# Moving the pooled clean-up and store of the counted features into the following feature, and respacing the row sums and buffer refills

A Trainium2 kernel in raw Bass, reviewed for correctness before it was run.

## The reference

~~~python
import numpy as np
import jax
import jax.numpy as jnp
def _softmax(x, axis=-1):
    return jax.nn.softmax(x, axis=axis)
def _gelu(x):
    return jax.nn.gelu(x, approximate=True)
def _silu(x):
    return jax.nn.silu(x)
def _sigmoid(x):
    return jax.nn.sigmoid(x)
def _layernorm(x, axis=-1, eps=1e-05):
    m = jnp.mean(x, axis=axis, keepdims=True)
    v = jnp.var(x, axis=axis, keepdims=True)
    return (x - m) / jnp.sqrt(v + eps)
def _scatter_add(tgt, idx, src, axis=0):
    return tgt.at[idx].add(src)
def _segment_sum(src, seg, n):
    return jax.ops.segment_sum(src, seg, n)
kernel_name = 'mk_rec_standalone_d1_rec_r8_12985b'
def setup_inputs(seed: int=0):
    np.random.seed(seed)
    _w = jnp.asarray
    def _rec_inputs():
        import jax
        import jax.numpy as jnp
        _rk = jax.random.key(seed)
        r_ids = jax.random.randint(jax.random.fold_in(_rk, 1), (512, 32, 20), 0, 12500, jnp.int32)
        r_lengths = jax.random.randint(jax.random.fold_in(_rk, 2), (512, 32), 0, 21, jnp.int32)
        return (r_ids, r_lengths)
    r_ids, r_lengths = _rec_inputs()
    def _L0_rec_setup():
        import jax, jax.numpy as jnp
        import numpy as np
        B, F, V, L, E = (512, 32, 12500, 20, 64)
        key = jax.random.key(seed)
        k1, k2, k3 = jax.random.split(key, 3)
        ids = jax.random.randint(k1, (B, F, L), 0, V, dtype=jnp.int64)
        lengths = jax.random.randint(k2, (B, F), 0, L + 1, dtype=jnp.int64)
        tables = jax.random.normal(k3, (F, V, E), dtype=jnp.float32) * 0.02
        return {'ids': ids, 'lengths': lengths, 'tables': tables}
    _L0_rec_all = _L0_rec_setup()
    _L0_rec_in = {k: v for k, v in _L0_rec_all.items() if k in ('tables',)}
    del _L0_rec_all
    return {'r_ids': r_ids, 'r_lengths': r_lengths, 'L0_rec_tables': _L0_rec_in['tables']}
def reference(r_ids, r_lengths, L0_rec_tables):
    import jax
    import jax.numpy as jnp
    def _L0_rec_ref(ids, lengths, tables):
        import jax, jax.numpy as jnp
        import numpy as np
        B, F, V, L, E = (512, 32, 12500, 20, 64)
        F_, V_, E_ = tables.shape
        Bq, _, L_ = ids.shape
        flat = tables.reshape(F_ * V_, E_)
        offs = jnp.arange(F_, dtype=ids.dtype)[None, :, None] * V_
        emb = flat[ids + offs]
        mask = (jnp.arange(L_) < lengths[..., None]).astype(emb.dtype)
        pooled = jnp.einsum('bfle,bfl->bfe', emb, mask)
        out = pooled.reshape(Bq, F_ * E_)
        return jnp.nan_to_num(out)
    y = _L0_rec_ref(r_ids, r_lengths, L0_rec_tables)
    return y
_drawn_inputs = setup_inputs
def setup_inputs(seed=0):
    import zlib
    import numpy as np
    out = dict(_drawn_inputs(seed))
    spreads = {}
    factors = {}
    for name, (base, spread) in spreads.items():
        noise = np.random.default_rng([zlib.crc32(name.encode()), seed]).standard_normal(out[name].shape)
        drawn = base * np.exp(spread * noise) if base else spread * noise
        out[name] = jnp.asarray(drawn.astype(out[name].dtype))
    for name, factor in factors.items():
        out[name] = (out[name] * factor).astype(out[name].dtype)
    return out
~~~

## The kernel before

This version passed the check below.

~~~python
from contextlib import ExitStack
import concourse.bass as bass
from concourse import mybir
P = 128
M = 15
TRIO = 3
GROUP = 2 * TRIO
SETS = 3
PARTS = 3
CHUNKS = 7
PER_CHUNK = 6
LAG = 3
SLOW = 2
BUFFERS = 4
FIFTH = (0, 2, 1, 3, 4)
UP = (True, True, False, False, True)
BUFFER = (0, 1, 0, 2, 3)
SLOTS = len(BUFFER)
BEGIN = 2
EARLY = 1
NEXT = ((2, 0), (1, 1), (0, 1), (3, 1), (4, 1))
SKIP = 1 << 22
DMA_SCRATCH = 15 * 1024
FMAX = 3.4028234663852886e38
MAGIC = 12582912.0
ALU = mybir.AluOpType
ACT = mybir.ActivationFunctionType
F32 = mybir.dt.float32
F16 = mybir.dt.float16
BF16 = mybir.dt.bfloat16
I32 = mybir.dt.int32
U8 = mybir.dt.uint8
AX_X = mybir.AxisListType.X
def geometry(B, V):
    J = -(-V // P)
    HALF = B // 2
    return J, HALF, 1 + CHUNKS * PER_CHUNK
def build_embedding_bag(nc, ids, lengths, tables, lookup_ids, lookup_lengths, lookup_place, ramps, triangle,
                        out_counted, out_gathered):
    B, F, L = ids.shape
    _, V, E = tables.shape
    J, HALF, GROUPS = geometry(B, V)
    G = F - M
    BLOCKS = B // P
    TILES = BLOCKS * G
    RANKS = TILES * P
    RECORD = L + 1
    WIDE = J * TRIO
    JC = J // CHUNKS
    CE = JC * E
    PADDED = GROUPS * GROUP
    N = M * 2 * GROUPS
    FULL, EXTRA = TILES // SLOTS, TILES % SLOTS
    TAKES = [FULL + (1 if k < EXTRA else 0) for k in range(SLOTS)]
    by_fifth = sorted(range(SLOTS), key=lambda k: FIFTH[k])
    FIRST = [sum(TAKES[m] for m in by_fifth[:FIFTH[k]]) for k in range(SLOTS)]
    COLUMN = [sum(TAKES[:k]) for k in range(SLOTS)]
    assert 0 < EXTRA and EXTRA >= EARLY and M - 2 <= FULL <= M and J % CHUNKS == 0 and PADDED >= HALF
    assert TRIO * L <= 64 and WIDE <= 512 and HALF == 2 * P and 2 * PARTS * E <= 512
    assert (M - 1) * V + J * P <= F * V and F * V + SKIP < 1 << 24
    table_rows = tables.rearrange("f v e -> (f v) e")
    sorted_records = nc.dram_tensor("sorted_records", (RANKS, RECORD), I32, kind="Internal").ap()
    counted_rows = out_counted.rearrange("(m p) n -> p m n", p=P)
    with ExitStack() as ctx:
        def sb(name, shape, dt):
            return ctx.enter_context(nc.sbuf_tensor(name, shape, dt))
        def psum(name, shape, dt):
            return ctx.enter_context(nc.psum_tensor(name, shape, dt))
        def sem(name):
            return ctx.enter_context(nc.semaphore(name))
        counts = [sb(f"counts{h}", [P, J, PADDED], BF16) for h in range(2)]
        table = sb("table", [P, PARTS, J * E], F32)
        onehot_p = sb("onehot_p", [P, PER_CHUNK // 2 + 1, P, 2], BF16)
        onehot_j = sb("onehot_j", [P, PER_CHUNK + 1, WIDE], BF16)
        ramp = sb("ramp", [P, 2 * P + WIDE], F16)
        place = sb("place", [P, 2], F32)
        p_of = sb("p_of", [P, N], U8)
        p_now = sb("p_now", [P, 2, GROUPS], F16)
        j_of = sb("j_of", [P, N], F16)
        pooled = sb("pooled", [P, BLOCKS * E], F32)
        row_now = sb("row_now", [P, BUFFERS, RECORD], I32)
        rows = sb("rows", [P, BUFFERS, L * E], F32)
        summed = sb("summed", [P, SLOTS * E], F32)
        place_summed = sb("place_summed", [P, SLOTS], I32)
        gathered = sb("gathered", [P, SLOTS * E], F32)
        place_now = sb("place_now", [P, SLOTS], I32)
        depth = sb("depth", [P, TILES], I32)
        arrival = sb("arrival", [P, TILES], I32)
        zero = sb("zero", [P, 1], F32)
        is_nan = sb("is_nan", [P, max(BLOCKS, SLOTS) * E], U8)
        rank = summed[:].bitcast(I32)[:, 0:TILES]
        FIRST_COLUMNS = slice(0, 2 * GROUPS)
        OTHER_COLUMNS = slice(2 * GROUPS, N)
        scratch = counts[1][:].rearrange("p a b -> p (a b)").bitcast(I32)
        at = [0]
        def piece(n, dt=I32):
            at[0] += n
            v = scratch[:, at[0] - n:at[0]]
            return v if dt == I32 else v.bitcast(dt)
        look_id, look_len = piece(N), piece(N)
        work_a, work_b = piece(N, F32), piece(N, F32)
        id_tile = piece(TILES * L).rearrange("p (k n) -> p k n", k=BLOCKS)
        len_tile = piece(TILES)
        first_row = piece(G * L).rearrange("p (f l) -> p f l", l=L)
        position = piece(G * L).rearrange("p (f l) -> p f l", l=L)
        masked = piece(G * L).rearrange("p (f l) -> p f l", l=L)
        value = piece(L + 1)
        last_rank = piece(TILES)
        length = piece(TILES, F32)
        has = piece((L + 1) * TILES, F32)
        until = piece((L + 1) * TILES, F32)
        before = piece(L + 1, F32)
        shift = piece(L + 1, F32)
        below = piece(L + 1, F32)
        rank_f, depth_f, arrival_f = piece(TILES, F32), piece(TILES, F32), piece(TILES, F32)
        halves = piece(P + L + 1).bitcast(F16)
        tri, has_sum, before_h = halves[:, 0:2 * P], halves[:, 2 * P:2 * P + L + 1], halves[:, 2 * P + L + 1:2 * (P + L + 1)]
        record_words = rows[:].rearrange("p s n -> p (s n)").bitcast(I32)[:, (BUFFERS * L * E - TILES * RECORD):]
        records = record_words.rearrange("p (t w) -> p t w", w=RECORD)
        pairs = [psum(f"pairs{s}", [P, 2, 512], F32) for s in range(SETS)]
        sums = [psum(f"sums{h}", [P, 512], F32) for h in range(2)]
        ramps_in = sem("ramps_in")
        first_lookups_in = sem("first_lookups_in")
        other_lookups_in = sem("other_lookups_in")
        gather_ids_in = sem("gather_ids_in")
        iotas_done = sem("iotas_done")
        prepared = sem("prepared")
        table_in = [sem(f"table_in{c}") for c in range(CHUNKS)]
        table_landed = sem("table_landed")
        rest_done = sem("rest_done")
        parts_ready = sem("parts_ready")
        table_used = sem("table_used")
        onehots_ready = sem("onehots_ready")
        counted = sem("counted")
        counts_saved = sem("counts_saved")
        sums_done = sem("sums_done")
        sums_read = sem("sums_read")
        p_now_ready = sem("p_now_ready")
        clean_step = sem("clean_step")
        waited = sem("waited")
        pooled_ready = sem("pooled_ready")
        pooled_stored = sem("pooled_stored")
        pooled_free = sem("pooled_free")
        lengths_in = sem("lengths_in")
        length_counts = sem("length_counts")
        ranked = sem("ranked")
        records_ready = sem("records_ready")
        records_out = sem("records_out")
        rows_zeroed = sem("rows_zeroed")
        records_gone = sem("records_gone")
        first_rows_in = sem("first_rows_in")
        depths_ready = sem("depths_ready")
        buffer_zeroed = [sem(f"buffer_zeroed{s}") for s in range(SLOTS)]
        row_now_in = [sem(f"row_now_in{s}") for s in range(SLOTS)]
        gathered_free = sem("gathered_free")
        fill_begun = sem("fill_begun")
        rows_in = [sem(f"rows_in{s}") for s in range(SLOTS)]
        added = sem("added")
        gathered_ready = sem("gathered_ready")
        gathered_stored = sem("gathered_stored")
        def group(f, h, c, i):
            return f * (2 * GROUPS) + c * PER_CHUNK + (h * GROUPS + i + 1)
        def buffer_p(i):
            return (0, 0) if i < 0 else (1 + i // 2, i % 2)
        def pair(h, i):
            return pairs[(h + i + 1) % SETS]
        def tile(b, k):
            return FIRST[k] + b if UP[k] else FIRST[k] + TAKES[k] - 1 - b
        def first_in_buffer(k):
            return BUFFER.index(BUFFER[k]) == k
        def known(n, below):
            return isinstance(n, int) and n < below
        block = ctx.enter_context(nc.Block())
        @block.sync
        def _(sp):
            sp.dma_start(look_id[:, FIRST_COLUMNS], lookup_ids[:, FIRST_COLUMNS]).then_inc(first_lookups_in, 16)
            sp.dma_start(look_len[:, FIRST_COLUMNS], lookup_lengths[:, FIRST_COLUMNS]).then_inc(first_lookups_in, 16)
            sp.dma_start(place[:], lookup_place).then_inc(ramps_in, 16)
            sp.dma_start(ramp[:], ramps).then_inc(ramps_in, 16)
            sp.dma_start(look_id[:, OTHER_COLUMNS], lookup_ids[:, OTHER_COLUMNS]).then_inc(other_lookups_in, 16)
            sp.dma_start(look_len[:, OTHER_COLUMNS], lookup_lengths[:, OTHER_COLUMNS]).then_inc(other_lookups_in, 16)
            sp.sem_inc(pooled_free, 1)
            def load(f, c):
                src = table_rows[bass.ds(f * V, J * P), :].rearrange("(p j) e -> p (j e)", j=J)
                sp.dma_start(table[:, 0, c * CE:(c + 1) * CE], src[:, c * CE:(c + 1) * CE]).then_inc(table_in[c], 16)
            def report(f, c):
                sp.wait_ge(table_in[c], f * 16 + 16)
                sp.sem_inc(table_landed, 1)
            def store(f):
                sp.wait_ge(pooled_ready, f + 1)
                sp.dma_start(counted_rows[:, :, bass.ds(f * E, E)],
                             pooled[:].rearrange("p (m e) -> p m e", e=E)).then_inc(pooled_stored, 16)
                sp.wait_ge(pooled_stored, f * 16 + 16)
                sp.sem_inc(pooled_free, 1)
            for c in range(CHUNKS):
                load(0, c)
            for c in range(CHUNKS):
                report(0, c)
            with sp.Fori(1, M) as f:
                for c in range(CHUNKS):
                    if c < CHUNKS - 1:
                        sp.wait_ge(table_used, (f - 1) * (CHUNKS - 1) + (c + 1))
                    else:
                        sp.wait_ge(sums_done, 2 * f)
                    load(f, c)
                    if c:
                        report(f, c - 1)
                report(f, CHUNKS - 1)
                store(f - 1)
            store(M - 1)
        @block.gpsimd
        def _(pool):
            for out, pattern, base, by in (
                (value, [[1, L + 1]], 0, 0),
                (first_row, [[V, G], [0, L]], M * V, 0),
                (position, [[0, G], [1, L]], 0, 0),
                (records[:, :, L], [[P, TILES]], 0, 1),
            ) + tuple(
                (last_rank[:, COLUMN[k]:COLUMN[k] + TAKES[k]], [[P if UP[k] else -P, TAKES[k]]], tile(0, k) * P + P - 1, 0)
                for k in range(SLOTS)
            ):
                nc.gpsimd.iota(out, pattern=pattern, base=base, channel_multiplier=by).then_inc(iotas_done, 1)
            last_row = pool.to_reg(F * V - 1)
            pool.sem_inc(gathered_free, 1)
            room = BUFFERS * L * E - TILES * RECORD
            all_rows = rows[:].rearrange("p s n -> p (s n)")
            nc.gpsimd.memset(all_rows[:, 0:room], 0.0).then_inc(rows_zeroed, 1)
            pool.wait_ge(records_ready, 1)
            for t in range(TILES):
                nc.gpsimd.indirect_dma_start(
                    out=sorted_records, out_offset=bass.IndirectOffsetOnAxis(ap=rank[:, t:t + 1], axis=0),
                    in_=records[:, t, :], in_offset=None).then_inc(records_out, 16)
            pool.wait_ge(records_out, 16 * TILES)
            for k in range(SLOTS):
                if first_in_buffer(k):
                    nc.gpsimd.dma_start(row_now[:, BUFFER[k], :],
                                        sorted_records[tile(0, k) * P:(tile(0, k) + 1) * P, :]).then_inc(first_rows_in, 16)
            nc.gpsimd.memset(record_words, 0).then_inc(records_gone, 1)
            pool.wait_ge(records_gone, 1)
            pool.wait_ge(rows_zeroed, 1)
            for k in range(SLOTS):
                if first_in_buffer(k):
                    pool.sem_inc(buffer_zeroed[k], 1)
            pool.wait_ge(depths_ready, 1)
            pool.wait_ge(first_rows_in, 16 * BUFFERS)
            def gather(b, k):
                pool.wait_ge(buffer_zeroed[k], b + 1)
                refills = b if first_in_buffer(k) else b + 1
                if not known(refills, 1):
                    pool.wait_ge(row_now_in[k], refills * 16)
                pool.sem_inc(fill_begun, 1)
                n = pool.value_load(depth[0:1, bass.ds(b + COLUMN[k], 1)], min_val=1, max_val=L)
                with ExitStack() as deeper:
                    for l in range(L):
                        if l:
                            deeper.enter_context(pool.If(n > l))
                        nc.gpsimd.indirect_dma_start(
                            out=rows[:, BUFFER[k], l * E:(l + 1) * E], out_offset=None, in_=table_rows,
                            in_offset=bass.IndirectOffsetOnAxis(ap=row_now[:, BUFFER[k], l:l + 1], axis=0),
                            bounds_check=last_row, oob_is_err=False).then_inc(rows_in[k], 16)
            def put(b, slots):
                pool.wait_ge(gathered_ready, b + 1)
                pool.sem_inc(fill_begun, 1)
                for k in range(slots):
                    nc.gpsimd.indirect_dma_start(
                        out=out_gathered, out_offset=bass.IndirectOffsetOnAxis(ap=place_now[:, k:k + 1], axis=0),
                        in_=gathered[:, k * E:(k + 1) * E], in_offset=None).then_inc(gathered_stored, 16)
            def free_gathered(b):
                pool.wait_ge(gathered_stored, (b + 1) * (16 * SLOTS))
                pool.sem_inc(gathered_free, 1)
            def batch(b, slots, first=False):
                for k in range(slots):
                    if k == 2 and not first:
                        put(b - 1, SLOTS)
                    if k == 4 and not first:
                        free_gathered(b - 1)
                    gather(b, k)
                if not first and slots < 3:
                    put(b - 1, SLOTS)
                if not first and slots < SLOTS:
                    free_gathered(b - 1)
            batch(0, SLOTS, first=True)
            with pool.Fori(1, FULL) as b:
                batch(b, SLOTS)
            batch(FULL, EXTRA)
            put(FULL, EXTRA)
            pool.wait_ge(gathered_stored, 16 * TILES)
        @block.scalar
        def _(act):
            act.dma_start(len_tile.rearrange("p (k f) -> p k f", k=BLOCKS),
                          lengths[:, M:F].rearrange("(k p) f -> p k f", p=P)).then_inc(lengths_in, 16)
            act.dma_start(tri, triangle).then_inc(lengths_in, 16)
            act.dma_start(id_tile, ids[:, M:F, :].rearrange("(k p) f l -> p k (f l)", p=P)).then_inc(gather_ids_in, 16)
            def save_counts(f, h, c, i):
                g = PER_CHUNK * c + (i + 1)
                act.wait_ge(counted, group(f, h, c, i) + 1)
                dst = counts[h][:, :, bass.ds(g * GROUP, GROUP)].rearrange("p j (t b) -> p t j b", t=2)
                src = pair(h, i)[:, :, 0:WIDE].rearrange("p t (j b) -> p t j b", b=TRIO)
                nc.scalar.activation(dst, src, ACT.Copy).then_inc(counts_saved, 1)
            def refill(b, k):
                act.wait_ge(added, b * SLOTS + (k + 1))
                n, later = NEXT[k]
                act.dma_start(row_now[:, BUFFER[k], :],
                              sorted_records[bass.ds(tile(b + later, n) * P, P), :]).then_inc(row_now_in[n], 16)
                nc.scalar.activation(rows[:, BUFFER[k], :], zero[:].to_broadcast([P, L * E]),
                                     ACT.Copy).then_inc(buffer_zeroed[n], 1)
            def feature(f):
                for h in range(2):
                    save_counts(f, h, 0, -1)
                    turns = (((0, 2, 2, (1,)), (2, 4, 2, (2,)), (4, CHUNKS, 2, ())),
                             ((0, 1, 2, (3,)), (1, 6, 2, (4,)), (6, CHUNKS, 1, (0,))))[h]
                    if h == 1 and isinstance(f, int) and f == 1:
                        turns = (0, BEGIN + 1, 1, (0,)), (BEGIN + 1, CHUNKS, 1, ())
                    for lo, hi, back, slots in turns:
                        with act.Fori(lo, hi) as c:
                            for i in range(PER_CHUNK):
                                save_counts(f, h, c, i)
                        for k in slots:
                            if not isinstance(f, int) or refilled(f - back, k):
                                refill(f - back, k)
            def refilled(b, k):
                n, later = NEXT[k]
                return 0 <= b < TAKES[k] and b + later < TAKES[n]
            for f in range(2):
                feature(f)
            with act.Fori(2, FULL) as f:
                feature(f)
            for f in range(FULL, M):
                feature(f)
            for b in range(M - 2, FULL + 1):
                for k in range(SLOTS):
                    if (b > M - 2 or k > 0) and refilled(b, k):
                        refill(b, k)
        @block.tensor
        def _(pe):
            def count(f, h, c, i):
                n = group(f, h, c, i)
                pe.wait_ge(onehots_ready, n + 1)
                free = n - (SETS - 2 if h == 0 and c == 0 and i < 1 else SETS - 1)
                if not known(free, 1):
                    pe.wait_ge(counts_saved, free)
                k, x = buffer_p(i)
                for t in range(2):
                    last = nc.tensor.matmul(pair(h, i)[:, t, 0:WIDE], onehot_p[64 * t:64 * t + 64, k, :, x],
                                            onehot_j[64 * t:64 * t + 64, i + 1, :], start=True, stop=True)
                last.then_inc(counted, 1)
            parts = table[:].bitcast(BF16).rearrange("p t (j e x) -> p t j e x", e=E, x=2)
            def multiply(h, j0, j1):
                for j in range(j0, j1):
                    for k in range(HALF // P):
                        last = nc.tensor.matmul(sums[h][:, k * PARTS * E:(k + 1) * PARTS * E],
                                                counts[h][:, j, k * P:(k + 1) * P], parts[:, :, j, :, 1],
                                                start=(j == 0 and k == 0), stop=(j == J - 1), skip_group_check=True)
                if j1 == J:
                    last.then_inc(sums_done, 1)
                elif h == 1 and j1 % JC == 0:
                    last.then_inc(table_used, 1)
            def phase(f, h, with_counts=True, with_products=True):
                if with_counts:
                    count(f, h, 0, -1)
                if with_products:
                    pe.wait_ge(counts_saved, group(f, h, 0, -1))
                    free = 2 * f + (h - 1)
                    if not known(free, 1):
                        pe.wait_ge(sums_read, free)
                for c in range(CHUNKS):
                    for i in range(PER_CHUNK):
                        if with_counts:
                            count(f, h, c, i)
                        if with_products:
                            if h == 1 and i == 0:
                                pe.wait_ge(parts_ready, f * CHUNKS + (c + 1))
                            multiply(1 - h, c * JC + i * JC // PER_CHUNK, c * JC + (i + 1) * JC // PER_CHUNK)
                    if c == 0 and not with_products:
                        rank_lengths()
            def rank_lengths():
                pe.wait_ge(length_counts, 1)
                nc.tensor.matmul(sums[0][:, 0:L + 1], tri[:, 0:P], has_sum, start=True, stop=False)
                nc.tensor.matmul(sums[0][:, 0:L + 1], tri[:, P:2 * P], before_h, start=False, stop=True)
                nc.tensor.matmul(sums[1][:, 0:L + 1], tri[:, P:2 * P], before_h, start=True, stop=True).then_inc(ranked, 1)
            phase(0, 0, with_products=False)
            phase(0, 1)
            with pe.Fori(1, M) as f:
                for h in range(2):
                    phase(f, h)
            phase(M, 0, with_counts=False)
        @block.vector
        def _(dve):
            done = [0]
            def step(ins):
                done[0] += 1
                ins.then_inc(prepared, 1)
                dve.wait_ge(prepared, done[0])
            def rows_of_block(k):
                idx = records[:, k * G:(k + 1) * G, 0:L]
                lens = len_tile[:, k * G:(k + 1) * G].unsqueeze(2).to_broadcast([P, G, L])
                nc.vector.tensor_tensor(masked, position, lens, ALU.is_ge)
                step(nc.vector.tensor_tensor(idx, id_tile[:, k, :].rearrange("p (f l) -> p f l", l=L), first_row, ALU.add))
                step(nc.vector.scalar_tensor_tensor(out=idx, in0=masked, scalar=float(SKIP), in1=idx,
                                                    op0=ALU.mult, op1=ALU.add))
            def by_value(x):
                return x.rearrange("p (v t) -> p v t", t=TILES)
            def over_tiles(x):
                return x.unsqueeze(2).to_broadcast([P, L + 1, TILES])
            def count_lengths():
                step(nc.vector.tensor_scalar(length, len_tile, 0.0, float(L), ALU.max, ALU.min))
                step(nc.vector.tensor_tensor(by_value(has), length.unsqueeze(1).to_broadcast([P, L + 1, TILES]),
                                             over_tiles(value), ALU.is_equal))
                step(nc.vector.tensor_tensor_scan(until, has, has, 0.0, ALU.add, ALU.max))
                ends = by_value(until)[:, :, TILES - 1]
                nc.vector.memset(before[:, 0:1], 0.0)
                step(nc.vector.tensor_copy(before[:, 1:L + 1], ends[:, 0:L]))
                nc.vector.tensor_copy(before_h, before)
                nc.vector.tensor_tensor(has_sum, ends, before, ALU.subtract).then_inc(length_counts, 1)
            def rank_bags():
                dve.wait_ge(ranked, 1)
                step(nc.vector.scalar_tensor_tensor(out=shift, in0=sums[0][:, 0:L + 1], scalar=-1.0, in1=before,
                                                    op0=ALU.add, op1=ALU.subtract))
                nc.vector.tensor_copy(below, sums[1][:, 0:L + 1])
                step(nc.vector.tensor_tensor(by_value(until), by_value(until), over_tiles(shift), ALU.add))
                step(nc.vector.tensor_tensor(until, until, has, ALU.mult))
                step(nc.vector.tensor_reduce(out=rank_f, in_=until.rearrange("p (v t) -> p t v", t=TILES),
                                             axis=AX_X, op=ALU.add))
                nc.vector.tensor_copy(rank, rank_f).then_inc(records_ready, 1)
            def find_depths():
                fits = has[:, 0:TILES * L].rearrange("p (t l) -> p t l", l=L)
                step(nc.vector.tensor_tensor(fits, below[:, 1:L + 1].unsqueeze(1).to_broadcast([P, TILES, L]),
                                             last_rank.unsqueeze(2).to_broadcast([P, TILES, L]), ALU.is_le))
                step(nc.vector.tensor_reduce(out=depth_f, in_=fits, axis=AX_X, op=ALU.add))
                step(nc.vector.tensor_scalar(depth_f, depth_f, 1.0, None, ALU.max))
                for k in range(SLOTS):
                    mine = slice(COLUMN[k], COLUMN[k] + TAKES[k])
                    nc.vector.tensor_tensor_scan(arrival_f[:, mine], depth_f[:, mine], depth_f[:, mine], 0.0, ALU.add, ALU.max)
                step(nc.vector.tensor_copy(depth[:], depth_f))
                step(nc.vector.tensor_scalar(arrival[:], arrival_f, 16.0, None, ALU.mult))
                dve.sem_inc(depths_ready, 1)
            def columns_of_lookups(part):
                a, b = work_a[:, part], work_b[:, part]
                step(nc.vector.tensor_scalar(a, look_id[:, part], 1.0 / J, 0.5 / J - 0.5, ALU.mult, ALU.add))
                step(nc.vector.tensor_scalar(b, a, MAGIC, MAGIC, ALU.add, ALU.subtract))
                nc.vector.tensor_copy(p_of[:, part], b)
                step(nc.vector.scalar_tensor_tensor(out=a, in0=b, scalar=-float(J), in1=look_id[:, part],
                                                    op0=ALU.mult, op1=ALU.add))
                step(nc.vector.tensor_scalar(b, a, float(TRIO), place[:, 1:2], ALU.mult, ALU.add))
                step(nc.vector.scalar_tensor_tensor(out=j_of[:, part], in0=look_len[:, part], scalar=place[:, 0:1], in1=b,
                                                    op0=ALU.is_gt, op1=ALU.mult))
            def between(c):
                if c == 0:
                    dve.wait_ge(iotas_done, 4 + SLOTS)
                    dve.wait_ge(lengths_in, 32)
                    count_lengths()
                elif c <= 2:
                    if c == 1:
                        dve.wait_ge(gather_ids_in, 16)
                    for k in range((c - 1) * BLOCKS // 2, c * BLOCKS // 2):
                        rows_of_block(k)
                elif c == 3:
                    rank_bags()
                elif c == 5:
                    dve.wait_ge(other_lookups_in, 32)
                    columns_of_lookups(OTHER_COLUMNS)
                elif c == 6:
                    find_depths()
            ramp_twice = ramp[:, 0:2 * P].rearrange("p (n x) -> p n x", x=2)
            def onehots(f, h, c, i):
                n = group(f, h, c, i)
                free = n - (PER_CHUNK - 2) if i % 2 == 0 else n - (PER_CHUNK - 1)
                if not known(free, 1):
                    dve.wait_ge(counted, free)
                k, x = buffer_p(i)
                if i < 0:
                    nc.vector.tensor_scalar(onehot_p[:, k, :, x], ramp_twice[:, :, 0], p_of[:, bass.ds(n, 1)], None,
                                            ALU.is_equal)
                elif x == 0:
                    mine = p_now[:, h, bass.ds(c * PER_CHUNK + (i + 1), 2)]
                    nc.vector.tensor_tensor(onehot_p[:, k, :, :], ramp_twice,
                                            mine.unsqueeze(1).to_broadcast([P, P, 2]), ALU.is_equal)
                nc.vector.tensor_scalar(onehot_j[:, i + 1, :], ramp[:, 2 * P:], j_of[:, bass.ds(n, 1)], None,
                                        ALU.is_equal).then_inc(onehots_ready, 1)
            def start_half(f, h):
                nc.vector.tensor_copy(p_now[:, h, :], p_of[:, bass.ds(group(f, h, 0, -1), GROUPS)]).then_inc(p_now_ready, 1)
                onehots(f, h, 0, -1)
                dve.wait_ge(p_now_ready, 2 * f + (h + 1))
                dve.sem_inc(waited, 1)
            def upper_halves(t):
                return table[:, t, :].bitcast(BF16).rearrange("p (n x) -> p n x", x=2)[:, :, 1]
            def cut_rest(f, c, part, parts, k):
                sl = bass.ds(c * CE + part * CE // parts, CE // parts)
                if part == 0:
                    dve.wait_ge(table_landed, f * CHUNKS + c + 1)
                nc.vector.tensor_tensor(table[:, 1, sl], table[:, 0, sl], upper_halves(0)[:, sl],
                                        ALU.subtract).then_inc(rest_done, 1)
            def cut_low(f, c, part, parts, k):
                sl = bass.ds(c * CE + part * CE // parts, CE // parts)
                dve.wait_ge(rest_done, f * (CHUNKS + SLOW) + k + 1)
                cut = nc.vector.tensor_tensor(table[:, 2, sl], table[:, 1, sl], upper_halves(1)[:, sl], ALU.subtract)
                if part == parts - 1:
                    cut.then_inc(parts_ready, 1)
            def nan_to_num(y, x, k):
                w = x.shape[1]
                nc.vector.tensor_tensor(is_nan[:, 0:w], x, x, ALU.not_equal).then_inc(clean_step, 1)
                nc.vector.tensor_scalar(y, x, FMAX, -FMAX, ALU.min, ALU.max).then_inc(clean_step, 1)
                dve.wait_ge(clean_step, k * 2 + 2)
                dve.sem_inc(waited, 1)
                return nc.vector.copy_predicated(y, is_nan[:, 0:w], zero[:].to_broadcast([P, w]))
            def read_sums(f, h):
                dve.wait_ge(sums_done, 2 * f + (h + 1))
                if h == 0:
                    dve.wait_ge(pooled_free, f + 1)
                nc.vector.tensor_reduce(
                    out=pooled[:, 2 * h * E:2 * (h + 1) * E].rearrange("p (k e) -> p k e", e=E),
                    in_=sums[h][:, 0:2 * PARTS * E].rearrange("p (k t e) -> p k e t", t=PARTS, e=E),
                    axis=AX_X, op=ALU.add).then_inc(sums_read, 1)
            def clean_pooled(f, uses):
                dve.wait_ge(sums_read, 2 * f + 3)
                nan_to_num(pooled[:], pooled[:], uses).then_inc(pooled_ready, 1)
            def add_rows(b, k):
                rows_then = dve.value_load(arrival[0:1, bass.ds(b + COLUMN[k], 1)], min_val=16, max_val=16 * L * (FULL + 1))
                dve.wait_ge(rows_in[k], rows_then)
                nc.vector.tensor_reduce(out=summed[:, k * E:(k + 1) * E],
                                        in_=rows[:, BUFFER[k], :].rearrange("p (l e) -> p e l", e=E),
                                        axis=AX_X, op=ALU.add)
                nc.vector.tensor_copy(place_summed[:, k:k + 1], row_now[:, BUFFER[k], L:L + 1]).then_inc(added, 1)
            def clean_gathered(b, slots, uses):
                dve.wait_ge(added, b * SLOTS + slots)
                dve.wait_ge(gathered_free, b + 1)
                nc.vector.tensor_copy(place_now[:, 0:slots], place_summed[:, 0:slots])
                nan_to_num(gathered[:, 0:slots * E], summed[:, 0:slots * E], uses).then_inc(gathered_ready, 1)
            def chunk(f, h, c, *cut):
                for i in range(PER_CHUNK):
                    onehots(f, h, c, i)
                    if cut and i == 1:
                        cut_rest(f, *cut)
                    if cut and i == 4:
                        cut_low(f, *cut)
            def feature(f):
                served = not known(f, 2)
                start_half(f, 0)
                chunk(f, 0, 0)
                if served:
                    add_rows(f - 2, 1)
                with dve.Fori(1, LAG) as c:
                    chunk(f, 0, c)
                read_sums(f - 1, 0)
                if served:
                    add_rows(f - 2, 2)
                with dve.Fori(0, SLOW) as c:
                    chunk(f, 0, c * 2 + LAG, c, 0, 2, c * 2)
                    chunk(f, 0, c * 2 + (LAG + 1), c, 1, 2, c * 2 + 1)
                if served:
                    add_rows(f - 2, 3)
                second_half(f)
            def second_half(f):
                served = not known(f, 2)
                start_half(f, 1)
                very_first = isinstance(f, int) and f == 1
                for lo, hi in ((0, BEGIN), (BEGIN, CHUNKS - SLOW)) if very_first else ((0, CHUNKS - SLOW),):
                    with dve.Fori(lo, hi) as c:
                        chunk(f, 1, c, c + SLOW, 0, 1, c + 2 * SLOW)
                    if very_first and hi == BEGIN:
                        add_rows(0, 0)
                if served:
                    add_rows(f - 2, 4)
                if not known(f, 1):
                    read_sums(f - 1, 1)
                chunk(f, 1, CHUNKS - 2)
                if served:
                    clean_gathered(f - 2, SLOTS, uses_before(f))
                if served:
                    add_rows(f - 1, 0)
                chunk(f, 1, CHUNKS - 1)
                if not known(f, 1):
                    if served:
                        dve.wait_ge(gathered_ready, f - 1)
                    clean_pooled(f - 1, uses_before(f) + 1 if served else 0)
            def uses_before(f):
                return 2 * f - 3
            def first_half_of_all():
                start_half(0, 0)
                for c in range(CHUNKS):
                    if c < LAG:
                        chunk(0, 0, c)
                    else:
                        k = c - LAG
                        chunk(0, 0, c, k // 2, k % 2, 2, k)
                    between(c)
            nc.vector.memset(zero[:], 0.0)
            dve.sem_inc(sums_read, 1)
            dve.wait_ge(ramps_in, 32)
            dve.wait_ge(first_lookups_in, 32)
            columns_of_lookups(FIRST_COLUMNS)
            first_half_of_all()
            second_half(0)
            feature(1)
            with dve.Fori(2, M) as f:
                feature(f)
            uses = uses_before(M)
            for b in range(M - 2, FULL + 1):
                slots = SLOTS if b < FULL else EXTRA
                for k in range(EARLY if b == M - 2 else 0, slots):
                    add_rows(b, k)
                clean_gathered(b, slots, uses)
                uses += 1
            for h in range(2):
                read_sums(M - 1, h)
            clean_pooled(M - 1, uses)
def kernel(r_ids, r_lengths, L0_rec_tables):
    import numpy as np
    import concourse.bacc as bacc
    from concourse.bass_utils import run_bass_kernel_spmd
    ids, lengths, tables = (np.ascontiguousarray(a) for a in (r_ids, r_lengths, L0_rec_tables))
    B, F, L = ids.shape
    _, V, E = tables.shape
    J, HALF, GROUPS = geometry(B, V)
    TILES = B // P * (F - M)
    def by_group(a):
        padded = np.zeros((2, GROUPS * GROUP, M, L), a.dtype)
        padded[:, :HALF] = a.reshape(2, HALF, M, L)
        there = np.zeros((2, 64, M, 2, GROUPS), a.dtype)
        there[:, :TRIO * L] = padded.reshape(2, GROUPS, 2, TRIO, M, L).transpose(2, 3, 5, 4, 0, 1).reshape(
            2, TRIO * L, M, 2, GROUPS)
        return there.reshape(P, M * 2 * GROUPS)
    place = np.zeros((2, 64, 2), np.float32)
    place[:, :, 0] = 1 << 20
    place[:, :TRIO * L, 0] = np.arange(TRIO * L) % L
    place[:, :TRIO * L, 1] = 1 + np.arange(TRIO * L) // L
    ramps = np.concatenate([np.arange(2 * P) // 2, 1 + np.arange(J * TRIO)]).astype(np.float16)
    arrays = {
        "ids": ids,
        "lengths": lengths,
        "tables": tables,
        "lookup_ids": by_group(ids[:, :M]),
        "lookup_lengths": by_group(np.broadcast_to(lengths[:, :M, None], (B, M, L))),
        "lookup_place": place.reshape(P, 2),
        "ramps": np.tile(ramps, (P, 1)),
        "triangle": np.concatenate([np.triu(np.ones((P, P)), 1), np.ones((P, P))], axis=1).astype(np.float16),
    }
    nc = bacc.Bacc("TRN2", target_bir_lowering=False, num_devices=1, dynamic_dma_scratch_size=DMA_SCRATCH)
    args = [nc.dram_tensor(n, a.shape, mybir.dt.from_np(a.dtype), kind="ExternalInput").ap()
            for n, a in arrays.items()]
    args.append(nc.dram_tensor("out_counted", (B, M * E), F32, kind="ExternalOutput").ap())
    args.append(nc.dram_tensor("out_gathered", (TILES * P, E), F32, kind="ExternalOutput").ap())
    build_embedding_bag(nc, *args)
    got = run_bass_kernel_spmd(nc, [arrays], core_ids=[0]).results[0]
    tiles = got["out_gathered"].reshape(B // P, F - M, P, E).transpose(0, 2, 1, 3).reshape(B, (F - M) * E)
    return np.concatenate([got["out_counted"], tiles], axis=1)
~~~

## The change

The change takes the NaN clean-up and store of a counted feature off the end of that feature's pipeline. `clean_pooled(f - 2)` now runs early in feature `f`, and the sync engine issues the store between table loads and collects its completion one load later. Reading the sums, adding gathered rows and refilling buffers are respaced over the first half, so that the Vector engine and the queues wait less. The tail after the loop cleans and stores the last two features.

~~~diff
--- before.py
+++ after.py
@@ -189,26 +189,36 @@
             def store(f):
                 sp.wait_ge(pooled_ready, f + 1)
                 sp.dma_start(counted_rows[:, :, bass.ds(f * E, E)],
                              pooled[:].rearrange("p (m e) -> p m e", e=E)).then_inc(pooled_stored, 16)
+            def free_pooled(f):
                 sp.wait_ge(pooled_stored, f * 16 + 16)
                 sp.sem_inc(pooled_free, 1)
             for c in range(CHUNKS):
                 load(0, c)
             for c in range(CHUNKS):
                 report(0, c)
-            with sp.Fori(1, M) as f:
+            def feature(f):
                 for c in range(CHUNKS):
                     if c < CHUNKS - 1:
                         sp.wait_ge(table_used, (f - 1) * (CHUNKS - 1) + (c + 1))
                     else:
                         sp.wait_ge(sums_done, 2 * f)
                     load(f, c)
                     if c:
                         report(f, c - 1)
+                    if not known(f, 2):
+                        if c == 1:
+                            store(f - 2)
+                        if c == 2:
+                            free_pooled(f - 2)
                 report(f, CHUNKS - 1)
-                store(f - 1)
-            store(M - 1)
+            feature(1)
+            with sp.Fori(2, M) as f:
+                feature(f)
+            for f in range(M - 2, M):
+                store(f)
+                free_pooled(f)
         @block.gpsimd
         def _(pool):
             for out, pattern, base, by in (
                 (value, [[1, L + 1]], 0, 0),
@@ -306,9 +316,9 @@
                                      ACT.Copy).then_inc(buffer_zeroed[n], 1)
             def feature(f):
                 for h in range(2):
                     save_counts(f, h, 0, -1)
-                    turns = (((0, 2, 2, (1,)), (2, 4, 2, (2,)), (4, CHUNKS, 2, ())),
+                    turns = (((0, 4, 2, (1,)), (4, 6, 2, (2,)), (6, CHUNKS, 2, ())),
                              ((0, 1, 2, (3,)), (1, 6, 2, (4,)), (6, CHUNKS, 1, (0,))))[h]
                     if h == 1 and isinstance(f, int) and f == 1:
                         turns = (0, BEGIN + 1, 1, (0,)), (BEGIN + 1, CHUNKS, 1, ())
                     for lo, hi, back, slots in turns:
@@ -535,21 +545,22 @@
                         cut_low(f, *cut)
             def feature(f):
                 served = not known(f, 2)
                 start_half(f, 0)
-                chunk(f, 0, 0)
+                with dve.Fori(0, LAG - 1) as c:
+                    chunk(f, 0, c)
+                if served:
+                    clean_pooled(f - 2, uses_before(f))
+                chunk(f, 0, LAG - 1)
                 if served:
                     add_rows(f - 2, 1)
-                with dve.Fori(1, LAG) as c:
-                    chunk(f, 0, c)
-                read_sums(f - 1, 0)
-                if served:
-                    add_rows(f - 2, 2)
-                with dve.Fori(0, SLOW) as c:
+                for c in range(SLOW):
                     chunk(f, 0, c * 2 + LAG, c, 0, 2, c * 2)
                     chunk(f, 0, c * 2 + (LAG + 1), c, 1, 2, c * 2 + 1)
-                if served:
-                    add_rows(f - 2, 3)
+                    if c == 0:
+                        read_sums(f - 1, 0)
+                    if served:
+                        add_rows(f - 2, c + 2)
                 second_half(f)
             def second_half(f):
                 served = not known(f, 2)
                 start_half(f, 1)
@@ -564,18 +575,14 @@
                 if not known(f, 1):
                     read_sums(f - 1, 1)
                 chunk(f, 1, CHUNKS - 2)
                 if served:
-                    clean_gathered(f - 2, SLOTS, uses_before(f))
+                    clean_gathered(f - 2, SLOTS, uses_before(f) + 1)
                 if served:
                     add_rows(f - 1, 0)
                 chunk(f, 1, CHUNKS - 1)
-                if not known(f, 1):
-                    if served:
-                        dve.wait_ge(gathered_ready, f - 1)
-                    clean_pooled(f - 1, uses_before(f) + 1 if served else 0)
             def uses_before(f):
-                return 2 * f - 3
+                return 2 * f - 4
             def first_half_of_all():
                 start_half(0, 0)
                 for c in range(CHUNKS):
                     if c < LAG:
@@ -593,9 +600,10 @@
             second_half(0)
             feature(1)
             with dve.Fori(2, M) as f:
                 feature(f)
-            uses = uses_before(M)
+            clean_pooled(M - 2, uses_before(M))
+            uses = uses_before(M) + 1
             for b in range(M - 2, FULL + 1):
                 slots = SLOTS if b < FULL else EXTRA
                 for k in range(EARLY if b == M - 2 else 0, slots):
                     add_rows(b, k)
~~~

## The check

The check is the build for the chip, then a run in the instruction-level simulator with its race detector on. The run must end, and the outputs must be finite and agree with the reference within bounds. The ways it can end:

A. it passes
B. a data race: two accesses to the same memory (SBUF, PSUM or DRAM) that nothing orders, a PSUM bank conflict among them
C. a semaphore race: a wait that different increments can meet, or an increment or clear that is not ordered with a wait and can change what the wait sees
D. deadlock or hang: instructions wait on each other for ever, whether the build finds the cycle, the simulator stops, or the run times out
E. NaN or inf turns up in an output or on the way
F. wrong values: finite, but they differ from the reference by more than the check allows
G. a read of memory that was never written or still holds another tile's data, or an access out of bounds
H. the build refuses the kernel: no space, an operand or instruction that the hardware rules do not allow, or a check of the builder such as low-precision accumulation
I. the chip stops the program with an error

## The review, before the run

**`pooled` and its semaphores.**
- `read_sums(f-1, 0)` needs `pooled_free >= f`. The initial increment plus `free_pooled(0..f-2)` gives exactly `f`.
- `clean_pooled(f-2)` waits for `sums_read >= 2f-1`. After `read_sums(f-2, 1)` the value is 2(f-2)+3 = 2f-1.
- Stores run 0..12 in the loop, then 13 and 14. `pooled_ready` reaches 14 before `store(13)` needs it.
- `read_sums(14, 0)` needs `pooled_free >= 15`, which `free_pooled(13)` gives.

**Deadlock.**
- Sync stops in `store(f-2)` at c=1, having waited for two `table_used` increments of this phase. TensorE then holds the one-hots of chunks 0 and 1, and Vector's next work is the clean-up.
- `free_pooled(f-2)` follows the third increment, which needs only chunk 2. Vector waits for it after chunk 4.
- `cut_rest(f, 0)` needs `report(f, 0)`, which precedes the store.
- ScalarE's `refill(f-2, 1)` comes after saving chunk 3, and its `add_rows` precedes chunk 3. `refill(f-2, 2)` comes after chunk 5, and its `add_rows` precedes chunk 5. Slot 3 is added before the second half. No cycle.

**`clean_step`.** The loop uses indices 2f-4 and 2f-3, so 0..25. The tail uses 26 for `clean_pooled(13)`, 27 for `clean_gathered(13)` and 28 for `clean_pooled(14)`. None is skipped or repeated.

**PSUM.** The moved `read_sums(f-1, 0)` reads `sums[0]` while TensorE writes `sums[1]` and the pair banks. `phase(f, 1)` still waits for `sums_read >= 2f`. Safe.

**Shapes and indices.** `cut_rest`/`cut_low` receive the same arguments with `c` now a Python int. `rest_done` still counts 4 + 5 = 9 per feature. Offsets with `f - 2` start at 0. No allocation changed.

**`is_nan`, the least trusted place.** Both clean-ups share this mask. `copy_predicated` reads it, and the next `nan_to_num` overwrites it. The old code put `dve.wait_ge(gathered_ready, f - 1)` between `clean_gathered(f-2)` and `clean_pooled(f-1)`. The change removes that wait.

Inside the loop another wait replaces it. After `clean_gathered(f-3)` the next feature runs `start_half`, whose `p_now_ready` wait is met by a later Vector instruction. That proves the predicated copy complete.

The tail call `clean_pooled(M - 2, uses_before(M))` has no `start_half` before it. The order there is `clean_gathered(12)`, `add_rows(13, 0)`, `chunk(14, 1, 6)`, `clean_pooled(13)`. The waits in between are:
- `sums_read >= 29`, met by `read_sums(13, 1)`, which precedes `clean_gathered(12)`.
- `rows_in[0]`, from `gather(13, 0)`. Pool issues that before `put(12)`, so it carries nothing from `gathered_ready` 13.
- `counted`, with free = n-4 or n-5. Even the last group of chunk 6 waits only for the last group of chunk 5, whose one-hots precede `clean_gathered(12)`.

So no semaphore orders the read of `is_nan[:, 0:320]` before the write of `is_nan[:, 0:256]`; only Vector program order does. The last call, `clean_pooled(14)`, is covered because its `sums_read` wait is met after `clean_gathered(13)`.

The doubt is whether the detector accepts a same-engine write after read. The passing version has one unguarded pair: the compare reads `pooled` and the next `tensor_scalar` overwrites it. That writer also reads `pooled` itself, so a detector keeping only the latest read per engine would miss it. Elsewhere the code guards such reuse, and the removed wait had no other visible purpose. The values should still be right, since many Vector instructions lie between the two.

**Numerics.** Arithmetic is unchanged.

Chances: A 0.37, B 0.53, C 0.02, D 0.04, E 0.005, F 0.015, G 0.005, H 0.01, I 0.005.

Forecast: B

## The result

The version failed with a data race.

~~~text
RaceCondition: Single-core race (core 0)
WRITE(is_nan) without proper synchronization with prior op READ(is_nan) which is DVE instruction #2538, but this WRITE is only synchronized with DVE instructions through #2537.
Prior Instruction I-6905 : DVE CopyPredicated out=[dt.float32@gathered_set:[[320, 128], [1, 320]]] in=[dt.uint8@is_nan_set:[[320, 128], [1, 320]], dt.float32@zero_set:[[1, 128], [0, 320]]]  update:S[gathered_ready]++1
Current Instruction I-6976 : DVE TensorTensor wait:S[sums_read]>=29 out=[dt.uint8@is_nan_set:[[320, 128], [1, 256]]] in=[dt.float32@pooled_set:[[256, 128], [1, 256]], dt.float32@pooled_set:[[256, 128], [1, 256]]] op=AluOpType.not_equal  update:S[clean_step]++1
~~~

## The repair

A later version passed the same check. Against the failing version:

~~~diff
--- before.py
+++ after.py
@@ -601,6 +601,7 @@
             feature(1)
             with dve.Fori(2, M) as f:
                 feature(f)
+            dve.wait_ge(gathered_ready, M - 2)
             clean_pooled(M - 2, uses_before(M))
             uses = uses_before(M) + 1
             for b in range(M - 2, FULL + 1):
~~~

## Why

`nan_to_num` uses one mask buffer, `is_nan`, for both clean-ups. The compare writes it, `copy_predicated(y, is_nan[:, 0:w], ...)` reads it, and the next clean-up's compare overwrites it.

Before the change, each feature from 2 on ended with `clean_gathered(f - 2, ...)`, `add_rows(f - 1, 0)`, `chunk(f, 1, CHUNKS - 1)`, then `dve.wait_ge(gathered_ready, f - 1)` and `clean_pooled(f - 1, ...)`. That wait is met by the predicated copy of `clean_gathered(f - 2)`, which carries `.then_inc(gathered_ready, 1)`. It therefore proved that the mask had been read.

The change moved `clean_pooled` into the next feature and deleted the wait. Inside the loop another wait stands in its place: `start_half(f, 0)` issues a `tensor_copy` and waits on `p_now_ready` for it, after the earlier predicated copy and before the new compare.

The tail has no such step. After `feature(14)`, the last trip, comes `clean_pooled(M - 2, uses_before(M))` with M - 2 = 13. The Vector order is:

1. `read_sums(13, 1)`, which brings `sums_read` to 29.
2. `chunk(14, 1, 5)`.
3. `clean_gathered(12, 5, 25)`. Its wait on `clean_step >= 52` covers its compare and its `tensor_scalar`. Its `copy_predicated`, 320 wide, then reads `is_nan`.
4. `add_rows(13, 0)` and `chunk(14, 1, 6)`.
5. `clean_pooled(13)`, which waits for `sums_read >= 2 * 13 + 3 = 29` and whose compare writes 256 columns of `is_nan`.

The message matches both ends. The prior instruction is the `CopyPredicated` into `gathered`, 320 wide, and the current one is the `TensorTensor` with `wait:S[sums_read]>=29` reading `pooled`. Among Vector's waits on `sums_read` in this version, only the tail's first `clean_pooled` asks for 29.

None of the waits after step 3 reaches that copy. The `sums_read` value was reached in step 1. `gather(13, 0)` is issued by Pool before `put(12)`, so `rows_in[0]` does not depend on the thirteenth `gathered_ready`. The `counted` waits of chunk 6 reach at most the last group of chunk 5.

The message's "through #2537", one short of the copy, fits the `tensor_scalar` proved by the `clean_step` wait. The tool does not name that instruction.

The repair is one line, `dve.wait_ge(gathered_ready, M - 2)`, before the tail's `clean_pooled`. `clean_gathered(0)` to `clean_gathered(12)` give 13 increments, so 13 means the last of those copies is complete. This is the deleted wait at its old last value, f - 1 = 13. It cures the missing order, since it waits for completion of the very read that was exposed. It cannot deadlock, because the increment comes from an earlier instruction of the same engine.

The other mask reuses in the tail were already ordered. `clean_gathered(13)` waits for `added >= 68`, and `clean_pooled(14)` for `sums_read >= 31`. Both values come from instructions after the previous predicated copy.

The Sync rearrangement, the new `turns`, the moved `read_sums` and the new `uses_before` have nothing to do with the fault. They stand unchanged in the version that passed.

The evidence does not settle why the detector accepts the unguarded in-place pair on `pooled` inside `nan_to_num`, which is in the passing versions too.

## On a chip

Harm on a chip looks unlikely, though no chip run is shown. The Trainium skill's VectorE page warns that the pipeline flush is no visibility fence, but it measured reads after writes, where one intervening Vector instruction removed the stale reads; here eleven compute instructions (two in `add_rows`, nine in the chunk) lie between the read and the overwrite. By the code, the check's finite tables would also leave both masks all zero, so even an early overwrite would not alter these outputs.

## The review in hindsight

The forecast was right in letter, buffer and place. The deciding step was to ask what the deleted `dve.wait_ge(gathered_ready, f - 1)` had protected, and then to treat the loop and the tail separately: "The tail call `clean_pooled(M - 2, uses_before(M))` has no `start_half` before it." It then went through each wait left in between and showed for each that the increment meeting it came before the predicated copy or did not depend on it. The tool's `sums_read>=29` is the value it computed.

It left 0.37 on a pass because it was unsure whether the detector accepts a same-engine write after read. The old code's explicit wait for a Vector increment by Vector itself was evidence for the stricter reading, and the review used it so.

One gap is real but harmless. Of the tail's mask reuses it checked `clean_pooled(13)` and `clean_pooled(14)`, but not `clean_gathered(13)` after `clean_pooled(13)`. That pair is ordered by `added >= 68`, which `add_rows(13, 2)` completes after the clean-up.

## What to carry to other kernels

When a change deletes a wait, list every buffer that the wait kept from being reused, including small shared scratch such as a mask, and find the new wait that orders each reuse. Check the loop body and the code after the loop separately, because a wait that covers the reuse inside the loop may be missing from the tail. A wait counts only if the increment that meets it comes from the access to be protected or from something ordered after it; a value already reached before that access does not order it. The race detector reported a write after read between two instructions of one engine, so program order on that engine alone cannot be relied on to satisfy this check.
